# A change to a kernel

A Trainium2 kernel in raw Bass. Each change is traced through the code before it is run; then its result is given, and at the end why.

## The inputs

The reference program's inputs, by name, type and shape:

~~~text
x: float32 [128, 64, 128]
ctx_1024: float32 [128, 64, 128]
L0_attn_Wq: float32 [128, 128]
L0_attn_Wk: float32 [128, 128]
L0_attn_Wv: float32 [128, 128]
L0_attn_Wo: float32 [128, 128]
L0_attn_omega: float32 [128, 64]
L0_attn_W1: float32 [128, 512]
L0_attn_b1: float32 [512]
L0_attn_W2: float32 [512, 128]
L0_attn_b2: float32 [128]
L0_attn_gamma: float32 [128]
L0_attn_beta: float32 [128]
L0_xattn_Wq: float32 [128, 128]
L0_xattn_Wk: float32 [128, 128]
L0_xattn_Wv: float32 [128, 128]
L0_ffn_wf: float32 [128, 128]
L0_ffn_uf: float32 [128, 128]
L0_ffn_bf: float32 [128]
L0_ffn_wi: float32 [128, 128]
L0_ffn_ui: float32 [128, 128]
L0_ffn_bi: float32 [128]
L0_ffn_wc: float32 [128, 128]
L0_ffn_uc: float32 [128, 128]
L0_ffn_bc: float32 [128]
L0_ffn_wo: float32 [128, 128]
L0_ffn_uo: float32 [128, 128]
L0_ffn_bo: float32 [128]
L0_ffn_in_c: float32 [128]
~~~

## The kernel

This version passes the check below. Parts that the changes do not touch are left out, as marked.

~~~python
from contextlib import ExitStack
import numpy as np
# ... lines 3 to 8 stand in the diff
AX = mybir.AxisListType
P = 128
SEQS, SEQ, D = 128, 64, 128
TOKENS = SEQS * SEQ
T = 2
BT = T * P
NB = TOKENS // BT
STEPS = BT // SEQ
HEADS, DH, M = 2, 64, 128
FC = 4
VW = D + 1
# ... lines 20 to 24 left out
GAMMA, THETA, SCALE_BASE = 0.96875, 10000.0, 512.0
# ... lines 26 to 31 left out
def offsets(cols):
    at, where = 0, {}
    for name, n in cols:
        where[name] = (at, at + n)
        at += n
    return where, at
def program(nc, x_rows, x_cols, ctx_cols, weights, bias_rows, consts, out):
    wat, wn = offsets(W_COLS)
    cat, cn = offsets(C_COLS)
    LAST = NB + 3
    LOOP0 = 4
    def live(b):
        return not isinstance(b, int) or 0 <= b < NB
    def nth(b, per, k):
        return b * per + k
    with ExitStack() as ctx:
        def sb(name, shape, dt=F32):
            return ctx.enter_context(nc.sbuf_tensor(name, shape, dt))
        def sem(name):
            return ctx.enter_context(nc.semaphore(name))
        wts = sb("wts", [P, wn])
        con = sb("con", [P, cn])
        bias_in = sb("bias_in", [3, 4 * D])
        bias_rest = sb("bias_rest", [3, 4 * D])
# ... lines 56 to 80 stand in the diff
        z_max = sb("z_max", [P, T, 4])
        z_bias = sb("z_bias", [P, T, 4])
        feat = sb("feat", [P, T, 4 * M])
        featT = sb("featT", [P, T, 4 * P])
        values = sb("values", [P, T, HEADS, VW])
        attn_w = sb("attn_w", [P, T, HEADS * P])
        den = sb("den", [P, T, HEADS])
# ... lines 88 to 98 stand in the diff
        k_c = sb("k_c", [P, BT])
        k_s = sb("k_s", [P, BT])
        kT = sb("kT", [P, BT])
        rv = sb("rv_tok", [P, T, D])
        ret_w = sb("ret_w", [P, T, P])
# ... lines 104 to 109 stand in the diff
        rstd = [sb(f"rstd{n}", [P, T]) for n in range(3)]
        wait_slot = sb("wait_slot", [P, 1])
        state = sb("state", [P, SEQ])
        gates = sb("gates", [P, 3, SEQ])
        keep = sb("keep", [P, SEQ])
        gain = sb("gain", [P, SEQ])
        x2_all = sb("x2_all", [P, TOKENS])
        zo_all = sb("zo_all", [P, TOKENS])
        state2 = sb("state2", [P, 2, SEQ])
        add_row = sb("add_row", [P, D])
        e_in = sb("e_in", [P, 2, GT * D])
        e_h = sb("e_h", [P, 2, GT * D])
        e_s = sb("e_s", [P, 2, GT * D])
        e_o = sb("e_o", [P, 2, GT * D])
        e_st = sb("e_st", [P, 2, GT, 6])
# ... lines 125 to 132 stand in the diff
        RSC, Y, ASC, ROUT, K, V = bank[5], bank[3], bank[6], bank[7], bank[2], bank[4]
        NUM, X1_T, X2_T = [bank[5], bank[6]], bank[3], bank[7]
        w_in, xT_in, xa_in, xb_in, ctx_in = (sem(n) for n in ("w_in", "xT_in", "xa_in", "xb_in", "ctx_in"))
        prep_mm, prep_dve, prep_pool, prep_chain = (sem(n) for n in ("prep_mm", "prep_dve", "prep_pool", "prep_chain"))
        (proj_mm, gatex_mm, zo_mm, step_mm, norm_T, q_mm, hid_mm, feat_T, rsc_mm, y_mm, asc_mm,
# ... lines 138 to 154 stand in the diff
        f_out1 = sem("f_out1")
        stored = [f_out, f_out1]
        block = ctx.enter_context(nc.Block())
        @block.sync
        def _(sp):
            sp.dma_start(wts[:], weights).then_inc(w_in, 16)
            sp.dma_start(con[:], consts).then_inc(w_in, 16)
            sp.dma_start(bias_in[:], bias_rows).then_inc(w_in, 16)
            def step(j):
# ... lines 164 to 170 stand in the diff
                    b = j - 1
                    if live(b - 1):
                        sp.wait_ge(u_v, nth(b - 1, T, T))
                    sp.dma_start(x_attn[:].rearrange("p t d -> p (t d)"),
                                 x_rows[bass.ds(b, 1), :, :].rearrange("o p n -> (o p) n")
                                 ).then_inc(xa_in, 16)
                if live(j - 2):
                    b = j - 2
                    if live(b - 1):
                        sp.wait_ge(xb_p, nth(b - 1, 1, 1))
                    sp.dma_start(x_mlp[:].rearrange("p t d -> p (t d)"),
                                 x_rows[bass.ds(b, 1), :, :].rearrange("o p n -> (o p) n")
                                 ).then_inc(xb_in, 16)
                    if live(b - 1):
                        sp.wait_ge(v_mm, nth(b - 1, 1, 1))
                    sp.dma_start(ctxT[:], ctx_cols[bass.ds(b, 1), :, :].rearrange("o p n -> (o p) n")
                                 ).then_inc(ctx_in, 16)
# ... lines 188 to 193 left out
            def store(g, odd):
                sp.wait_ge(f_o, g + 1)
                sp.dma_start(out[bass.ds(g, 1), :, :].rearrange("o p n -> (o p) n"),
                             e_o[:, odd, :]).then_inc(stored[odd], 16)
            with sp.Fori(0, NG - 1, 2) as g:
                store(g, 0)
                store(g + 1, 1)
            for odd in range(2):
                sp.wait_ge(stored[odd], 16 * (NG // 2))
        @block.tensor
        def _(pe):
            pe.wait_ge(w_in, 48)
            for h in range(HEADS):
                r = slice(DH * h, DH * h + DH)
                pe.matmul(bank[2 + h][:, 0:P], w("aq_T")[r, :], w("omega_T")[r, :], start=True, stop=True)
# ... lines 209 to 252 stand in the diff
                for t in range(T):
                    mm = pe.transpose(dst[:, t * P:(t + 1) * P], src[:, t, :], ident)
                mm.then_inc(done, 1)
            def body(i):
                if live(i):
                    front(i, 0)
# ... lines 259 to 283 stand in the diff
                    step(i - 3, 1)
                if live(i):
                    for t in range(T):
                        pe.wait_ge(exp_a, nth(i, T, t + 1))
                        for j in range(4):
# ... lines 289 to 294 stand in the diff
                    if live(i):
                        pe.wait_ge(sq_a, nth(i, T, 2))
                        pe.wait_ge(val_a, nth(i, T, 2))
                    for t in range(T):
# ... lines 299 to 311 stand in the diff
                        for h in range(HEADS):
                            at = (t * HEADS + h) * P
# ... lines 314 to 321 stand in the diff
                    for t in range(T):
# ... lines 323 to 332 stand in the diff
                    mm.then_inc(v_mm, 1)
                if live(i):
                    pe.wait_ge(aw_v, nth(i, 1, 1))
                    pe.wait_ge(val_a, nth(i, T, T))
                    for t in range(T):
                        for h in range(HEADS):
                            mm = pe.matmul(NUM[t][:, h * VW:(h + 1) * VW], attn_w[:, t, h * P:(h + 1) * P],
                                           values[:, t, h, :], start=True, stop=True)
                        mm.then_inc(num_mm, 1)
                if live(i - 1):
                    pe.wait_ge(x1_v, nth(i - 1, 1, 1))
                    turn(X1_T, x1, x1_T)
                if live(i - 3):
                    step(i - 3, 3)
                if live(i - 2):
                    pe.wait_ge(x2_v, nth(i - 2, 1, 1))
                    turn(X2_T, x2, x2_T)
            for i in range(LOOP0):
                body(i)
            with pe.Fori(LOOP0, NB) as i:
                body(i)
# ... lines 354 to 360 stand in the diff
        def _(act):
            act.wait_ge(w_in, 48)
            act.wait_ge(prep_dve, 1)
            def squares(b, t):
                act.wait_ge(proj_mm, nth(b, T, t + 1))
                act.activation(qk_sq[:, t, :], VQ[t][:, 2 * P:4 * P], ACT.Square).then_inc(sq_a, 1)
                if live(b - 1):
                    act.wait_ge(num_mm, nth(b - 1, T, t + 1))
                act.activation(values[:, t, :, 0:D], VQ[t][:, 0:2 * P].rearrange("p (h d) -> p h d", h=HEADS),
                               ACT.Copy).then_inc(val_a, 1)
            def features(b, t):
                act.wait_ge(bias_v, nth(b, T, t + 1))
                for j in range(4):
                    ins = act.activation(feat[:, t, j * M:(j + 1) * M], Z[t][:, j * P:(j + 1) * P], ACT.Exp,
                                         bias=z_bias[:, t, j:j + 1])
# ... lines 376 to 403 stand in the diff
                    for t in range(T):
# ... lines 405 to 427 stand in the diff
                if not first:
                    act.wait_ge(f_s, g - 1)
                act.activation(e_h[:, odd, :], e_in[:, odd, :], ACT.Tanh).then_inc(f_tanh, 1)
            last(0, 0, True)
            last(1, 1, True)
            with act.Fori(2, NG - 1, 2) as g:
# ... lines 434 to 436 left out
        def _(dve):
            for t in range(T):
                nc.vector.memset(values[:, t, :, D:VW], 1.0)
            dve.memset(ones3[:], 1.0)
            dve.memset(minus_half[:], -0.5)
# ... lines 442 to 452 stand in the diff
            dve.wait_ge(prep_chain, 2)
            dve.tensor_copy(bias_piece[:, 1, :], bias_rest[:]).then_inc(prep_chain, 1)
            dve.wait_ge(prep_chain, 3)
            dve.tensor_tensor(bias_rest[:], bias_rest[:], bias_piece[:, 1, :], ALU.subtract).then_inc(prep_chain, 1)
            dve.wait_ge(prep_chain, 4)
            dve.tensor_copy(bias_piece[:, 2, :], bias_rest[:]).then_inc(prep_chain, 1)
            dve.wait_ge(prep_chain, 5)
            pick = c("part")[0:3, :]
            dve.tensor_scalar(bias_sum[:], bias_piece[:, 0, :], pick[:, 0:1], None, ALU.mult).then_inc(prep_chain, 1)
            dve.wait_ge(prep_chain, 6)
            dve.scalar_tensor_tensor(bias_sum[:], bias_piece[:, 1, :], pick[:, 1:2], bias_sum[:], ALU.mult,
                                     ALU.add).then_inc(prep_chain, 1)
            dve.wait_ge(prep_chain, 7)
            dve.scalar_tensor_tensor(bias_sum[:], bias_piece[:, 2, :], pick[:, 2:3], bias_sum[:], ALU.mult,
                                     ALU.add).then_inc(prep_chain, 1)
            dve.wait_ge(prep_chain, 8)
            dve.tensor_scalar(bias_parts[:, 0:2 * D], bias_sum[:, 0:2 * D], 0.5, None, ALU.mult)
            dve.tensor_copy(bias_parts[:, 2 * D:4 * D], bias_sum[:, 2 * D:4 * D])
# ... lines 471 to 485 stand in the diff
                dve.tensor_reduce(z_top[:, t, :], Z[t][:].rearrange("p (j m) -> p j m", j=4), AX.X, ALU.max)
                dve.wait_ge(sq_a, nth(b, T, t + 1))
                dve.tensor_reduce(sq_sum[:, t, :], qk_sq[:, t, :].rearrange("p (j d) -> p j d", j=4), AX.X,
                                  ALU.add).then_inc(top_v, 1)
                half_scale2 = -0.5 * float(DH) ** -0.5
                dve.wait_ge(top_v, nth(b, T, t + 1))
                dve.scalar_tensor_tensor(z_max[:, t, :], sq_sum[:, t, :], half_scale2, z_top[:, t, :],
                                         ALU.mult, ALU.add).then_inc(max_v, 1)
                dve.wait_ge(max_v, nth(b, T, t + 1))
                dve.scalar_tensor_tensor(z_bias[:, t, :], sq_sum[:, t, :], half_scale2, z_max[:, t, :],
                                         ALU.mult, ALU.subtract).then_inc(bias_v, 1)
            def cell(b, k):
                dve.wait_ge(tanh_a, nth(b, STEPS, k + 1))
                dve.scalar_tensor_tensor(keep[:], gates[:, 0, :], 1.0, state[:], ALU.add, ALU.mult)
                dve.scalar_tensor_tensor(gain[:], gates[:, 1, :], 1.0, gates[:, 2, :], ALU.add,
                                         ALU.mult).then_inc(parts_v, 1)
                dve.wait_ge(parts_v, nth(b, STEPS, k + 1))
                dve.scalar_tensor_tensor(state[:], keep[:], 0.5, gain[:], ALU.mult, ALU.add).then_inc(state_v, 1)
            def stats(n, src, b):
                for t in range(T):
                    ins = dve.bn_stats(st[n][:, t, :], src[:, t, :])
# ... lines 507 to 512 left out
            def normalise(n, dst, src, b, done):
                dve.wait_ge(rs_p[n], nth(b, 1, 1))
                for t in range(T):
                    ins = dve.tensor_scalar(dst[:, t, :], src[:, t, :], mv[n][:, t, 0:1], rstd[n][:, t:t + 1],
                                            ALU.subtract, ALU.mult)
# ... lines 518 to 523 stand in the diff
                if live(i - 1):
                    normalise(0, u_n, u, i - 1, un_v)
                if live(i - 3):
# ... lines 527 to 548 stand in the diff
                    dve.tensor_tensor(s1[:].rearrange("p t d -> p (t d)"), Y[:, 0:BT],
# ... lines 550 to 569 stand in the diff
                    dve.tensor_tensor(k_c[:].rearrange(three_dims, s=STEPS), K[:, 0:BT].rearrange(three_dims, s=STEPS),
                                      turned("k_cos"), ALU.mult)
                    dve.tensor_tensor(k_s[:].rearrange(three_dims, s=STEPS),
                                      K[:, BT:2 * BT].rearrange(three_dims, s=STEPS),
                                      turned("k_sin"), ALU.mult).then_inc(kmul_v, 1)
                if live(i - 2):
                    if live(i - 3):
                        dve.wait_ge(keep_p, nth(i - 3, 1, 1))
                    normalise(2, x2, s2, i - 2, x2_v)
                if live(i):
                    dve.wait_ge(xa_in, nth(i, 16, 16))
                    for t in range(T):
                        dve.wait_ge(num_mm, nth(i, T, t + 1))
                        sums = NUM[t][:, 0:HEADS * VW].rearrange("p (h n) -> p h n", h=HEADS)[:, :, D]
                        dve.tensor_scalar(den[:, t, :], sums, FEAT_EPS, None, ALU.add).then_inc(den_v, 1)
                        dve.wait_ge(den_v, nth(i, T, t + 1))
                        dve.reciprocal(rden[:, t, :], den[:, t, :]).then_inc(rden_v, 1)
                        dve.wait_ge(rden_v, nth(i, T, t + 1))
                        dve.scalar_tensor_tensor(u[:, t, :], NUM[t][:, 0:D], rden[:, t, 0:1], x_attn[:, t, :],
                                                 ALU.mult, ALU.add).then_inc(u0_v, 1)
                        dve.wait_ge(u0_v, nth(i, T, t + 1))
                        dve.scalar_tensor_tensor(u[:, t, :], NUM[t][:, VW:VW + D], rden[:, t, 1:2], u[:, t, :],
# ... lines 592 to 600 stand in the diff
                body(i)
            for i in range(NB, LAST):
                body(i)
            dve.wait_ge(state_v, STEPS * NB + 1)
            for n in range(2):
                dve.tensor_copy(state2[:, n, :], state[:]).then_inc(f_st2, 1)
            dve.wait_ge(f_add_mm, 1)
            dve.tensor_copy(add_row[:], bank[2][:, 0:D]).then_inc(f_add, 1)
            def summed(g, odd, first):
# ... lines 610 to 612 left out
                dve.tensor_tensor(e_s[:, odd, :], x2_all[:, bass.ds(g * (GT * D), GT * D)], e_h[:, odd, :],
                                  ALU.add).then_inc(f_s, 1)
# ... lines 615 to 623 left out
            def scaled(g, odd, first):
# ... lines 625 to 627 left out
                for t in range(GT):
                    r = slice(t * D, (t + 1) * D)
                    ins = dve.tensor_scalar(e_o[:, odd, r], e_s[:, odd, r], e_mv[:, odd, t, 0:1],
                                            e_rs[:, odd, t:t + 1], ALU.subtract, ALU.mult)
# ... lines 632 to 637 left out
            with dve.Fori(2, NG - 3, 2) as g:
# ... lines 639 to 641 left out
                scaled(g + 1, 1, False)
            summed(NG - 1, 1, False)
            scaled(NG - 2, 0, False)
            scaled(NG - 1, 1, False)
# ... lines 646 to 654 stand in the diff
            def root(n, b):
                pool.wait_ge(mv_v[n], nth(b, 1, 1))
# ... lines 657 to 663 stand in the diff
                    if live(b - 1):
                        pool.wait_ge(s1_v, nth(b - 1, 1, 1))
                    pool.tensor_tensor(x_mlp_b[:], x_mlp[:], w("b2").unsqueeze(1).broadcast_to([P, T, D]),
                                       ALU.add).then_inc(xb_p, 1)
                if live(i - 2):
# ... lines 669 to 691 stand in the diff
            def enter(g, odd, first):
                if not first:
                    pool.wait_ge(f_tanh, g - 1)
                pool.tensor_tensor(e_in[:, odd, :].rearrange("p (t d) -> p t d", t=GT),
                                   zo_all[:, bass.ds(g * (GT * D), GT * D)].rearrange("p (t d) -> p t d", t=GT),
                                   add_row[:].unsqueeze(1).broadcast_to([P, GT, D]), ALU.add).then_inc(f_in, 1)
            def rooted(g, odd):
                pool.wait_ge(f_mv, g + 1)
                pool.tensor_tensor(e_ve[:, odd, :], e_mv[:, odd, :, 1], ln_eps[:, 1, :], ALU.add).then_inc(f_ve, 1)
# ... lines 701 to 704 left out
            with pool.Fori(0, NG - 3, 2) as g:
# ... lines 706 to 711 left out
def tables():
    f = np.float32
    pos = np.arange(SEQ, dtype=f)
    half = D // 2
    vec = (np.arange(0, D, 2, dtype=f) + f(0.4 * D)) / f(1.4 * D)
    scale = vec[None, :] ** (pos / f(SCALE_BASE))[:, None]
# ... lines 718 to 731 left out
def kernel(**inputs):
# ... lines 733 to 738 left out
    pack = {
# ... lines 740 to 743 left out
        "beta": a["L0_attn_beta"][:, None], "b2": np.tile(a["L0_attn_b2"][None, :], (P, 1)),
# ... lines 745 to 765 left out
~~~

## The check

Each version is built for the chip and then run in the instruction-level simulator with its race detector on. The run must end, and the outputs must be finite and agree with the reference within bounds. A version can fail by a data race, a semaphore race, a deadlock, NaN or inf, wrong values, a read of memory that it has not written, or a refusal by the build. The simulator fills memory that was never written with NaN and refuses most reads of bytes that still belong to an earlier tile.

## Change 1, to the kernel above

~~~diff
--- before.py
+++ after.py
@@ -3,6 +3,7 @@
 import concourse.bass as bass
 from concourse import mybir
 F32 = mybir.dt.float32
+F32R = mybir.dt.float32r
 BF16 = mybir.dt.bfloat16
 ALU = mybir.AluOpType
 ACT = mybir.ActivationFunctionType
@@ -56,25 +57,34 @@
         bias_sum = sb("bias_sum", [3, 4 * D])
         bias_piece = sb("bias_piece", [3, 3, 4 * D], BF16)
         bias_parts = sb("bias_parts", [3, 4 * D], BF16)
-        ones3 = sb("ones3", [3, P], BF16)
-        front_w = sb("front_w", [P, 8 * P])
-        rq_rot = sb("rq_rot", [P, D])
-        rk_rot = sb("rk_rot", [P, D])
-        gate_w = sb("gate_w", [P, 3, D])
+        ones3 = sb("ones3", [3, BT], BF16)
+        split_at, split_n = offsets([("front", 8 * P),
+                                     ("w1", FC * P), ("rq", D), ("rq_rot", D), ("rk", D), ("rk_rot", D),
+                                     ("gate_w", 3 * D)])
+        sw = sb("sw", [P, split_n])
+        sw_hi = sb("sw_hi", [P, split_n], F32R)
+        sw_lo = sb("sw_lo", [P, split_n], F32R)
+        b1 = sb("b1_beta", [P, FC])
         gate_u = sb("gate_u", [P, 3, D])
         out_u = sb("out_u", [P, D])
         ln_eps = sb("ln_eps", [P, 2, 4])
         minus_half = sb("minus_half", [P, 4])
         def w(name):
             return wts[:, wat[name][0]:wat[name][1]]
+        def s(name, of):
+            return of[:, split_at[name][0]:split_at[name][1]]
         def c(name):
             return con[:, cat[name][0]:cat[name][1]]
         ident = c("ident")
         xT = sb("xT", [P, BT])
+        x_hi = sb("x_hi", [P, BT], F32R)
+        x_lo = sb("x_lo", [P, BT], F32R)
         x_attn = sb("x_attn", [P, T, D])
         x_mlp = sb("x_mlp", [P, T, D])
         x_mlp_b = sb("x_mlp_b", [P, T, D])
         ctxT = sb("ctxT", [P, BT])
+        ctx_hi = sb("ctx_hi", [P, BT], F32R)
+        ctx_lo = sb("ctx_lo", [P, BT], F32R)
         qk_sq = sb("qk_sq", [P, T, 2 * D])
         z_top = sb("z_top", [P, T, 4])
         sq_sum = sb("sq_sum", [P, T, 4])
@@ -88,11 +98,14 @@
         rden = sb("rden", [P, T, HEADS])
         u = sb("u", [P, T, D])
         u_n = sb("u_n", [P, T, D])
-        hT = sb("hT", [P, BT])
+        n_hi = sb("n_hi", [P, BT], F32R)
+        n_lo = sb("n_lo", [P, BT], F32R)
         hidden = sb("hidden", [P, FC, BT])
         s1 = sb("s1", [P, T, D])
         x1 = sb("x1", [P, T, D])
         x1T = sb("x1T", [P, BT])
+        x1_hi = sb("x1_hi", [P, BT], F32R)
+        x1_lo = sb("x1_lo", [P, BT], F32R)
         q_c = sb("q_c", [P, BT])
         q_s = sb("q_s", [P, BT])
         qT = sb("qT", [P, BT])
@@ -104,6 +117,8 @@
         s2 = sb("s2", [P, T, D])
         x2 = sb("x2", [P, T, D])
         x2T = sb("x2T", [P, BT])
+        x2_hi = sb("x2_hi", [P, BT], F32R)
+        x2_lo = sb("x2_lo", [P, BT], F32R)
         st = [sb(f"st{n}", [P, T, 6]) for n in range(3)]
         mv = [sb(f"mv{n}", [P, T, 2]) for n in range(3)]
         ve = [sb(f"ve{n}", [P, T]) for n in range(3)]
@@ -125,8 +140,8 @@
         e_mv = sb("e_mv", [P, 2, GT, 2])
         e_ve = sb("e_ve", [P, 2, GT])
         e_rs = sb("e_rs", [P, 2, GT])
-        bank = [ctx.enter_context(nc.psum_tensor(f"bank{n}", [P, 512], F32)) for n in range(8)]
-        GATE = [bank[0], bank[1]]
+        GATE = ctx.enter_context(nc.psum_tensor("gate_banks", [P, 1024], F32))
+        bank = [None, None] + [ctx.enter_context(nc.psum_tensor(f"bank{n}", [P, 512], F32)) for n in range(2, 8)]
         Z = [bank[2], bank[4]]
         VQ = [bank[3], bank[5]]
         ZO, NORM_T, Q, HID, FEAT_T = bank[7], bank[6], bank[3], [bank[6], bank[7]], [bank[2], bank[4]]
@@ -138,17 +153,21 @@
          rout_mm, k_mm, v_mm, num_mm, x1_T, x2_T) = (sem(n) for n in (
              "proj_mm", "gatex_mm", "zo_mm", "step_mm", "norm_T", "q_mm", "hid_mm", "feat_T",
              "rsc_mm", "y_mm", "asc_mm", "rout_mm", "k_mm", "v_mm", "num_mm", "x1_T", "x2_T"))
-        sq_a, val_a, exp_a, hT_a, hid_a, featT_a, v_a, x1T_a, x2T_a, tanh_a = (sem(n) for n in (
-            "sq_a", "val_a", "exp_a", "hT_a", "hid_a", "featT_a", "v_a", "x1T_a", "x2T_a", "tanh_a"))
+        (xhi_a, chi_a, sq_a, val_a, exp_a, nhi_a, hid_a, featT_a, v_a, x1T_a, x1hi_a, x2T_a, x2hi_a,
+         tanh_a) = (sem(n) for n in (
+             "xhi_a", "chi_a", "sq_a", "val_a", "exp_a", "nhi_a", "hid_a", "featT_a", "v_a", "x1T_a",
+             "x1hi_a", "x2T_a", "x2hi_a", "tanh_a"))
         (top_v, max_v, bias_v, zo_v, parts_v, state_v, un_v, qmul_v, rw_v, s1_v, aw_v, s2_v, x1_v,
-         kmul_v, den_v, rden_v, u0_v, u_v, x2_v) = (sem(n) for n in (
+         kmul_v, den_v, rden_v, u0_v, u_v, x2_v, nlo_v, x2lo_v) = (sem(n) for n in (
              "top_v", "max_v", "bias_v", "zo_v", "parts_v", "state_v", "un_v", "qmul_v", "rw_v",
-             "s1_v", "aw_v", "s2_v", "x1_v", "kmul_v", "den_v", "rden_v", "u0_v", "u_v", "x2_v"))
+             "s1_v", "aw_v", "s2_v", "x1_v", "kmul_v", "den_v", "rden_v", "u0_v", "u_v", "x2_v",
+             "nlo_v", "x2lo_v"))
         st_v = [sem(f"st{n}_v") for n in range(3)]
         mv_v = [sem(f"mv{n}_v") for n in range(3)]
         ve_p = [sem(f"ve{n}_p") for n in range(3)]
         rs_p = [sem(f"rs{n}_p") for n in range(3)]
-        q_p, k_p, xb_p, keep_p = (sem(n) for n in ("q_p", "k_p", "xb_p", "keep_p"))
+        q_p, k_p, xb_p, keep_p, xlo_p, clo_p, x1lo_p = (sem(n) for n in (
+            "q_p", "k_p", "xb_p", "keep_p", "xlo_p", "clo_p", "x1lo_p"))
         (f_st2, f_add_mm, f_add, f_in, f_tanh, f_s, f_st, f_mv, f_ve, f_rs, f_o, f_out) = (sem(n) for n in (
             "f_st2", "f_add_mm", "f_add", "f_in", "f_tanh", "f_s", "f_st", "f_mv", "f_ve", "f_rs",
             "f_o", "f_out"))
@@ -164,7 +183,7 @@
                 if live(j):
                     b = j
                     if live(b - 1):
-                        sp.wait_ge(proj_mm, nth(b - 1, T, T))
+                        sp.wait_ge(xlo_p, nth(b - 1, 1, 1))
                     sp.dma_start(xT[:], x_cols[bass.ds(b, 1), :, :].rearrange("o p n -> (o p) n")
                                  ).then_inc(xT_in, 16)
                 if live(j - 1):
@@ -209,44 +228,51 @@
                 pe.matmul(bank[2 + h][:, P:2 * P], w("ak_T")[r, :], w("omega_T")[r, :], start=True, stop=True)
                 pe.matmul(bank[2 + h][:, 2 * P:3 * P], w("av_T")[r, :], w("ao")[r, :],
                           start=True, stop=True).then_inc(prep_mm, 1)
+            for f in range(FC):
+                mm = pe.matmul(bank[4][:, f:f + 1], w("w1")[:, f * P:(f + 1) * P], w("beta"), start=True, stop=True)
+            mm.then_inc(prep_mm, 1)
             pe.wait_ge(prep_dve, 1)
             pe.wait_ge(prep_pool, 1)
+            def three(dst, lhs_lo, lhs_hi, rhs_lo, rhs_hi, start=True):
+                pe.matmul(dst, lhs_lo, rhs_hi, start=start, stop=False, skip_group_check=not start)
+                pe.matmul(dst, lhs_hi, rhs_lo, start=False, stop=False, skip_group_check=not start)
+                return pe.matmul(dst, lhs_hi, rhs_hi, start=False, stop=True, skip_group_check=not start)
             def front(b, t):
                 if t == 0:
-                    pe.wait_ge(xT_in, nth(b, 16, 16))
+                    pe.wait_ge(xhi_a, nth(b, 1, 1))
+                    pe.wait_ge(xlo_p, nth(b, 1, 1))
                 if live(b - 2) and t == 0:
                     pe.wait_ge(kmul_v, nth(b - 2, 1, 1))
-                if live(b - 2) and t == 0:
-                    pe.wait_ge(x1T_a, nth(b - 2, 1, 1))
+                    pe.wait_ge(x1hi_a, nth(b - 2, 1, 1))
                 if live(b - 2) and t == 1:
                     pe.wait_ge(v_a, nth(b - 2, 1, 1))
                 if live(b - 1) and t == 1:
                     pe.wait_ge(u_v, nth(b - 1, T, 1))
-                tile = xT[:, t * P:(t + 1) * P]
-                pe.matmul(Z[t][:], tile, front_w[:, 0:512], start=True, stop=True)
-                pe.matmul(VQ[t][:], tile, front_w[:, 512:1024], start=True, stop=True).then_inc(proj_mm, 1)
+                r = slice(t * P, (t + 1) * P)
+                w_lo, w_hi = s("front", sw_lo), s("front", sw_hi)
+                three(Z[t][:], x_lo[:, r], x_hi[:, r], w_lo[:, 0:512], w_hi[:, 0:512])
+                three(VQ[t][:], x_lo[:, r], x_hi[:, r], w_lo[:, 512:1024], w_hi[:, 512:1024]).then_inc(proj_mm, 1)
             def gates_x(b):
                 pe.wait_ge(x2T_a, nth(b, 1, 1))
+                pe.wait_ge(x2lo_v, nth(b, 1, 1))
                 if live(b - 1):
                     pe.wait_ge(tanh_a, nth(b - 1, STEPS, STEPS))
-                for t in range(T):
-                    for g in range(3):
-                        pe.matmul(GATE[t][:, g * P:(g + 1) * P], bias_parts[:, g * D:(g + 1) * D], ones3[:],
-                                  start=(g == 0), stop=False, skip_group_check=True)
-                    for g in range(3):
-                        mm = pe.matmul(GATE[t][:, g * P:(g + 1) * P], gate_w[:, g, :],
-                                       x2T[:, t * P:(t + 1) * P], start=False, stop=False,
-                                       skip_group_check=True)
+                for g in range(3):
+                    pe.matmul(GATE[:, g * BT:(g + 1) * BT], bias_parts[:, g * D:(g + 1) * D], ones3[:],
+                              start=(g != 1), stop=False, skip_group_check=True)
+                for g in range(3):
+                    r = slice(g * D, (g + 1) * D)
+                    three(GATE[:, g * BT:(g + 1) * BT], s("gate_w", sw_lo)[:, r], s("gate_w", sw_hi)[:, r],
+                          x2_lo[:], x2_hi[:], start=False)
                 for t in range(T):
                     mm = pe.matmul(ZO[:, t * P:(t + 1) * P], x2T[:, t * P:(t + 1) * P], w("wo"),
                                    start=True, stop=True)
                 mm.then_inc(zo_mm, 1)
             def step(b, k):
                 pe.wait_ge(state_v, nth(b, STEPS, k + 1))
-                t, half = k // 2, k % 2
                 for g in range(3):
-                    at = g * P + half * SEQ
-                    mm = pe.matmul(GATE[t][:, at:at + SEQ], gate_u[:, g, :], state[:],
+                    at = g * BT + k * SEQ
+                    mm = pe.matmul(GATE[:, at:at + SEQ], gate_u[:, g, :], state[:],
                                    start=False, stop=True, skip_group_check=True)
                 mm.then_inc(step_mm, 1)
             def turn(dst, src, done):
@@ -259,25 +285,28 @@
                 if live(i - 3):
                     gates_x(i - 3)
                     step(i - 3, 0)
-                if live(i):
-                    front(i, 1)
                 if live(i - 1):
                     pe.wait_ge(un_v, nth(i - 1, 1, 1))
                     turn(NORM_T, u_n, norm_T)
-                if live(i - 2):
-                    pe.wait_ge(x1T_a, nth(i - 2, 1, 1))
+                if live(i):
+                    front(i, 1)
+                if live(i - 2):
+                    pe.wait_ge(x1lo_p, nth(i - 2, 1, 1))
                     if live(i):
                         pe.wait_ge(sq_a, nth(i, T, 1))
                         pe.wait_ge(val_a, nth(i, T, 1))
-                    pe.matmul(Q[:, 0:BT], w("rq"), x1T[:], start=True, stop=True)
-                    pe.matmul(Q[:, BT:2 * BT], rq_rot[:], x1T[:], start=True, stop=True).then_inc(q_mm, 1)
-                if live(i - 1):
-                    pe.wait_ge(hT_a, nth(i - 1, 1, 1))
+                    three(Q[:, 0:BT], s("rq", sw_lo), s("rq", sw_hi), x1_lo[:], x1_hi[:])
+                    three(Q[:, BT:2 * BT], s("rq_rot", sw_lo), s("rq_rot", sw_hi), x1_lo[:],
+                          x1_hi[:]).then_inc(q_mm, 1)
+                if live(i - 1):
+                    pe.wait_ge(nhi_a, nth(i - 1, 1, 1))
+                    pe.wait_ge(nlo_v, nth(i - 1, 1, 1))
                     if live(i - 3):
                         pe.wait_ge(zo_v, nth(i - 3, 1, 1))
                     for f in range(FC):
-                        mm = pe.matmul(HID[f // 2][:, (f % 2) * BT:(f % 2 + 1) * BT],
-                                       w("w1")[:, f * P:(f + 1) * P], hT[:], start=True, stop=True)
+                        r = slice(f * P, (f + 1) * P)
+                        mm = three(HID[f // 2][:, (f % 2) * BT:(f % 2 + 1) * BT], s("w1", sw_lo)[:, r],
+                                   s("w1", sw_hi)[:, r], n_lo[:], n_hi[:])
                         if f % 2 == 1:
                             mm.then_inc(hid_mm, 1)
                 if live(i - 3):
@@ -289,6 +318,15 @@
                             mm = pe.transpose(FEAT_T[t][:, j * P:(j + 1) * P],
                                               feat[:, t, j * M:(j + 1) * M], ident)
                         mm.then_inc(feat_T, 1)
+                if live(i - 1):
+                    pe.wait_ge(hid_a, nth(i - 1, FC, FC))
+                    if live(i - 2):
+                        pe.wait_ge(qmul_v, nth(i - 2, 1, 1))
+                    for t in range(T):
+                        for f in range(FC):
+                            mm = pe.matmul(Y[:, t * P:(t + 1) * P], hidden[:, f, t * P:(t + 1) * P],
+                                           w("w2")[:, f * P:(f + 1) * P], start=(f == 0), stop=(f == FC - 1))
+                    mm.then_inc(y_mm, 1)
                 if live(i - 2):
                     pe.wait_ge(q_p, nth(i - 2, 1, 1))
                     pe.wait_ge(k_p, nth(i - 2, 1, 1))
@@ -299,13 +337,6 @@
                         r = slice(t * P, (t + 1) * P)
                         mm = pe.matmul(RSC[:, r], kT[:, r], qT[:, r], start=True, stop=True)
                     mm.then_inc(rsc_mm, 1)
-                if live(i - 1):
-                    pe.wait_ge(hid_a, nth(i - 1, FC, FC))
-                    for t in range(T):
-                        for f in range(FC):
-                            mm = pe.matmul(Y[:, t * P:(t + 1) * P], hidden[:, f, t * P:(t + 1) * P],
-                                           w("w2")[:, f * P:(f + 1) * P], start=(f == 0), stop=(f == FC - 1))
-                    mm.then_inc(y_mm, 1)
                 if live(i):
                     pe.wait_ge(featT_a, nth(i, T, T))
                     for t in range(T):
@@ -314,8 +345,6 @@
                             mm = pe.matmul(ASC[:, at:at + P], featT[:, t, (HEADS + h) * P:(HEADS + h + 1) * P],
                                            featT[:, t, h * P:(h + 1) * P], start=True, stop=True)
                     mm.then_inc(asc_mm, 1)
-                if live(i - 3):
-                    step(i - 3, 2)
                 if live(i - 2):
                     pe.wait_ge(rw_v, nth(i - 2, 1, 1))
                     pe.wait_ge(v_a, nth(i - 2, 1, 1))
@@ -323,10 +352,14 @@
                         mm = pe.matmul(ROUT[:, t * P:(t + 1) * P], ret_w[:, t, :], rv[:, t, :],
                                        start=True, stop=True)
                     mm.then_inc(rout_mm, 1)
-                if live(i - 1):
-                    pe.wait_ge(ctx_in, nth(i - 1, 16, 16))
-                    pe.matmul(K[:, 0:BT], w("rk"), ctxT[:], start=True, stop=True)
-                    pe.matmul(K[:, BT:2 * BT], rk_rot[:], ctxT[:], start=True, stop=True).then_inc(k_mm, 1)
+                if live(i - 3):
+                    step(i - 3, 2)
+                if live(i - 1):
+                    pe.wait_ge(chi_a, nth(i - 1, 1, 1))
+                    pe.wait_ge(clo_p, nth(i - 1, 1, 1))
+                    three(K[:, 0:BT], s("rk", sw_lo), s("rk", sw_hi), ctx_lo[:], ctx_hi[:])
+                    three(K[:, BT:2 * BT], s("rk_rot", sw_lo), s("rk_rot", sw_hi), ctx_lo[:],
+                          ctx_hi[:]).then_inc(k_mm, 1)
                     for t in range(T):
                         mm = pe.matmul(V[:, t * P:(t + 1) * P], ctxT[:, t * P:(t + 1) * P], w("rv"),
                                        start=True, stop=True)
@@ -354,7 +387,7 @@
             for i in range(NB, LAST):
                 body(i)
             pe.wait_ge(f_st2, 2)
-            pe.matmul(bank[2][:, 0:D], ones3[:], bias_parts[:, 3 * D:4 * D], start=True, stop=False)
+            pe.matmul(bank[2][:, 0:D], ones3[:, 0:P], bias_parts[:, 3 * D:4 * D], start=True, stop=False)
             pe.matmul(bank[2][:, 0:D], state2[:].rearrange("p a b -> p (a b)"), out_u[:],
                       start=False, stop=True).then_inc(f_add_mm, 1)
         @block.scalar
@@ -376,28 +409,33 @@
                 ins.then_inc(exp_a, 1)
             def tanh(b, k):
                 act.wait_ge(step_mm, nth(b, STEPS, k + 1))
-                view = GATE[k // 2][:, 0:3 * P].rearrange("p (g n) -> p g n", g=3)
-                act.activation(gates[:], view[:, :, (k % 2) * SEQ:(k % 2 + 1) * SEQ], ACT.Tanh).then_inc(tanh_a, 1)
+                view = GATE[:, 0:3 * BT].rearrange("p (g n) -> p g n", g=3)
+                act.activation(gates[:], view[:, :, k * SEQ:(k + 1) * SEQ], ACT.Tanh).then_inc(tanh_a, 1)
+            def x_part(b):
+                act.wait_ge(xT_in, nth(b, 16, 16))
+                if live(b - 1):
+                    act.wait_ge(proj_mm, nth(b - 1, T, T))
+                act.activation(x_hi[:], xT[:], ACT.Copy).then_inc(xhi_a, 1)
             def body(i):
+                if isinstance(i, int) and i == 0:
+                    x_part(0)
                 if live(i):
                     squares(i, 0)
                     features(i, 0)
                 if live(i - 3):
                     tanh(i - 3, 0)
+                if live(i - 1):
+                    act.wait_ge(norm_T, nth(i - 1, 1, 1))
+                    act.activation(n_hi[:], NORM_T[:, 0:BT], ACT.Copy).then_inc(nhi_a, 1)
                 if live(i):
                     squares(i, 1)
-                if live(i - 1):
-                    act.wait_ge(norm_T, nth(i - 1, 1, 1))
-                    act.activation(hT[:], NORM_T[:, 0:BT], ACT.Identity, bias=w("beta"),
-                                   scale=w("gamma")).then_inc(hT_a, 1)
-                if live(i):
                     features(i, 1)
                 if live(i - 1):
                     for f in range(FC):
                         if f % 2 == 0:
                             act.wait_ge(hid_mm, nth(i - 1, 2, f // 2 + 1))
                         act.activation(hidden[:, f, :], HID[f // 2][:, (f % 2) * BT:(f % 2 + 1) * BT], ACT.Relu,
-                                       bias=w("b1")[:, f:f + 1]).then_inc(hid_a, 1)
+                                       bias=b1[:, f:f + 1]).then_inc(hid_a, 1)
                 if live(i - 3):
                     tanh(i - 3, 1)
                 if live(i):
@@ -405,23 +443,32 @@
                         act.wait_ge(feat_T, nth(i, T, t + 1))
                         act.activation(featT[:, t, :], FEAT_T[t][:], ACT.Copy, bias=FEAT_EPS,
                                        scale=float(M) ** -0.5).then_inc(featT_a, 1)
+                if live(i - 1):
+                    act.wait_ge(ctx_in, nth(i - 1, 16, 16))
+                    if live(i - 2):
+                        act.wait_ge(k_mm, nth(i - 2, 1, 1))
+                    act.activation(ctx_hi[:], ctxT[:], ACT.Copy).then_inc(chi_a, 1)
                 if live(i - 3):
                     tanh(i - 3, 2)
+                if not (isinstance(i, int) and not live(i + 1)):
+                    x_part(i + 1)
                 if live(i - 1):
                     act.wait_ge(v_mm, nth(i - 1, 1, 1))
                     act.activation(rv[:].rearrange("p t d -> p (t d)"), V[:, 0:BT], ACT.Copy).then_inc(v_a, 1)
                     act.wait_ge(x1_T, nth(i - 1, 1, 1))
                     act.activation(x1T[:], X1_T[:, 0:BT], ACT.Copy).then_inc(x1T_a, 1)
+                    act.activation(x1_hi[:], X1_T[:, 0:BT], ACT.Copy).then_inc(x1hi_a, 1)
                 if live(i - 3):
                     tanh(i - 3, 3)
                 if live(i - 2):
                     act.wait_ge(x2_T, nth(i - 2, 1, 1))
                     act.activation(x2T[:], X2_T[:, 0:BT], ACT.Copy).then_inc(x2T_a, 1)
+                    act.activation(x2_hi[:], X2_T[:, 0:BT], ACT.Copy).then_inc(x2hi_a, 1)
             for i in range(LOOP0):
                 body(i)
-            with act.Fori(LOOP0, NB) as i:
-                body(i)
-            for i in range(NB, LAST):
+            with act.Fori(LOOP0, NB - 1) as i:
+                body(i)
+            for i in range(NB - 1, LAST):
                 body(i)
             def last(g, odd, first):
                 act.wait_ge(f_in, g + 1)
@@ -442,11 +489,15 @@
             dve.memset(ln_eps[:, 0, :], ATTN_LN_EPS)
             dve.memset(ln_eps[:, 1, :], LN_EPS)
             dve.wait_ge(w_in, 48)
-            for src, dst in (("rq", rq_rot), ("rk", rk_rot)):
-                s = w(src).rearrange("p (n two) -> p n two", two=2)
-                d = dst[:].rearrange("p (n two) -> p n two", two=2)
-                dve.tensor_scalar(d[:, :, 0], s[:, :, 1], -1.0, None, ALU.mult)
-                dve.tensor_copy(d[:, :, 1], s[:, :, 0])
+            for name in ("rq", "rk"):
+                src = w(name).rearrange("p (n two) -> p n two", two=2)
+                dst = s(name + "_rot", sw).rearrange("p (n two) -> p n two", two=2)
+                dve.tensor_scalar(dst[:, :, 0], src[:, :, 1], -1.0, None, ALU.mult)
+                dve.tensor_copy(dst[:, :, 1], src[:, :, 0])
+                dve.tensor_copy(s(name, sw), w(name))
+            dve.tensor_scalar(s("w1", sw), w("w1"), w("gamma"), None, ALU.mult)
+            for g, name in enumerate(("wf", "wi", "wc")):
+                dve.tensor_scalar(s("gate_w", sw)[:, g * D:(g + 1) * D], w(name), 0.5 if g < 2 else 1.0, None, ALU.mult)
             dve.tensor_copy(bias_piece[:, 0, :], bias_in[:]).then_inc(prep_chain, 1)
             dve.wait_ge(prep_chain, 1)
             dve.tensor_tensor(bias_rest[:], bias_in[:], bias_piece[:, 0, :], ALU.subtract).then_inc(prep_chain, 1)
@@ -471,15 +522,21 @@
             dve.memset(state[:], 2.0).then_inc(prep_chain, 1)
             dve.wait_ge(prep_chain, 9)
             dve.tensor_scalar(state[:], state[:], w("c0"), None, ALU.mult).then_inc(state_v, 1)
-            dve.wait_ge(prep_mm, HEADS)
+            dve.wait_ge(prep_mm, HEADS + 1)
+            fw = s("front", sw)
             for h in range(HEADS):
                 r = slice(h * P, (h + 1) * P)
-                dve.tensor_scalar(front_w[:, 0:2 * P][:, r], bank[2 + h][:, 0:P], float(DH) ** -0.25, None, ALU.mult)
-                dve.tensor_scalar(front_w[:, 2 * P:4 * P][:, r], bank[2 + h][:, P:2 * P], float(DH) ** -0.25,
+                dve.tensor_scalar(fw[:, 0:2 * P][:, r], bank[2 + h][:, 0:P], float(DH) ** -0.25, None, ALU.mult)
+                dve.tensor_scalar(fw[:, 2 * P:4 * P][:, r], bank[2 + h][:, P:2 * P], float(DH) ** -0.25,
                                   None, ALU.mult)
-                dve.tensor_copy(front_w[:, 4 * P:6 * P][:, r], bank[2 + h][:, 2 * P:3 * P])
-            dve.tensor_copy(front_w[:, 6 * P:7 * P], w("aq"))
-            dve.tensor_copy(front_w[:, 7 * P:8 * P], w("ak")).then_inc(prep_dve, 1)
+                dve.tensor_copy(fw[:, 4 * P:6 * P][:, r], bank[2 + h][:, 2 * P:3 * P])
+            dve.tensor_tensor(b1[:], bank[4][:, 0:FC], w("b1"), ALU.add)
+            dve.tensor_copy(fw[:, 6 * P:7 * P], w("aq"))
+            dve.tensor_copy(fw[:, 7 * P:8 * P], w("ak")).then_inc(prep_chain, 1)
+            dve.wait_ge(prep_chain, 10)
+            dve.tensor_copy(sw_hi[:], sw[:]).then_inc(prep_chain, 1)
+            dve.wait_ge(prep_chain, 11)
+            dve.tensor_tensor(sw_lo[:], sw[:], sw_hi[:].bitcast(F32), ALU.subtract).then_inc(prep_dve, 1)
             dve.wait_ge(prep_pool, 1)
             def z_shift(b, t):
                 dve.wait_ge(proj_mm, nth(b, T, t + 1))
@@ -518,6 +575,7 @@
                 ins.then_inc(done, 1)
             def turned(table):
                 return c(table).unsqueeze(1).broadcast_to([P, STEPS, SEQ])
+            three_dims = "p (s n) -> p s n"
             def body(i):
                 if live(i):
                     z_shift(i, 0)
@@ -527,22 +585,20 @@
                     dve.wait_ge(zo_mm, nth(i - 3, 1, 1))
                     dve.tensor_copy(zo_all[:, bass.ds((i - 3) * BT, BT)], ZO[:, 0:BT]).then_inc(zo_v, 1)
                     cell(i - 3, 0)
+                if live(i - 1):
+                    dve.wait_ge(nhi_a, nth(i - 1, 1, 1))
+                    dve.tensor_tensor(n_lo[:], NORM_T[:, 0:BT], n_hi[:].bitcast(F32), ALU.subtract).then_inc(nlo_v, 1)
                 if live(i):
                     z_shift(i, 1)
                 if live(i - 2):
                     dve.wait_ge(q_mm, nth(i - 2, 1, 1))
-                    three = "p (s n) -> p s n"
-                    dve.tensor_tensor(q_c[:].rearrange(three, s=STEPS), Q[:, 0:BT].rearrange(three, s=STEPS),
+                    dve.tensor_tensor(q_c[:].rearrange(three_dims, s=STEPS), Q[:, 0:BT].rearrange(three_dims, s=STEPS),
                                       turned("q_cos"), ALU.mult)
-                    dve.tensor_tensor(q_s[:].rearrange(three, s=STEPS), Q[:, BT:2 * BT].rearrange(three, s=STEPS),
+                    dve.tensor_tensor(q_s[:].rearrange(three_dims, s=STEPS),
+                                      Q[:, BT:2 * BT].rearrange(three_dims, s=STEPS),
                                       turned("q_sin"), ALU.mult).then_inc(qmul_v, 1)
                 if live(i - 3):
                     cell(i - 3, 1)
-                if live(i - 2):
-                    dve.wait_ge(rsc_mm, nth(i - 2, 1, 1))
-                    dve.tensor_tensor(ret_w[:], RSC[:, 0:BT].rearrange("p (t n) -> p t n", t=T),
-                                      c("decay").unsqueeze(1).broadcast_to([P, T, P]),
-                                      ALU.mult).then_inc(rw_v, 1)
                 if live(i - 1):
                     dve.wait_ge(y_mm, nth(i - 1, 1, 1))
                     dve.wait_ge(xb_p, nth(i - 1, 1, 1))
@@ -550,20 +606,25 @@
                                       x_mlp_b[:].rearrange("p t d -> p (t d)"), ALU.add).then_inc(s1_v, 1)
                     dve.wait_ge(s1_v, nth(i - 1, 1, 1))
                     stats(1, s1, i - 1)
+                if live(i - 2):
+                    dve.wait_ge(rsc_mm, nth(i - 2, 1, 1))
+                    dve.tensor_tensor(ret_w[:], RSC[:, 0:BT].rearrange("p (t n) -> p t n", t=T),
+                                      c("decay").unsqueeze(1).broadcast_to([P, T, P]),
+                                      ALU.mult).then_inc(rw_v, 1)
                 if live(i):
                     dve.wait_ge(asc_mm, nth(i, 1, 1))
                     dve.tensor_tensor(attn_w[:].rearrange("p t (h n) -> p (t h) n", h=HEADS),
                                       ASC[:].rearrange("p (j n) -> p j n", j=T * HEADS),
                                       c("causal").unsqueeze(1).broadcast_to([P, T * HEADS, P]),
                                       ALU.mult).then_inc(aw_v, 1)
-                if live(i - 3):
-                    cell(i - 3, 2)
                 if live(i - 2):
                     dve.wait_ge(rout_mm, nth(i - 2, 1, 1))
                     dve.tensor_tensor(s2[:].rearrange("p t d -> p (t d)"), ROUT[:, 0:BT],
                                       x1[:].rearrange("p t d -> p (t d)"), ALU.add).then_inc(s2_v, 1)
                     dve.wait_ge(s2_v, nth(i - 2, 1, 1))
                     stats(2, s2, i - 2)
+                if live(i - 3):
+                    cell(i - 3, 2)
                 if live(i - 1):
                     normalise(1, x1, s1, i - 1, x1_v)
                     dve.wait_ge(k_mm, nth(i - 1, 1, 1))
@@ -592,9 +653,11 @@
                                                  ALU.mult, ALU.add).then_inc(u_v, 1)
                     dve.wait_ge(u_v, nth(i, T, T))
                     stats(0, u, i)
+                if live(i - 2):
+                    dve.wait_ge(x2hi_a, nth(i - 2, 1, 1))
+                    dve.tensor_tensor(x2_lo[:], x2T[:], x2_hi[:].bitcast(F32), ALU.subtract).then_inc(x2lo_v, 1)
                 if live(i - 3):
                     cell(i - 3, 3)
-            three_dims = "p (s n) -> p s n"
             for i in range(LOOP0):
                 body(i)
             with dve.Fori(LOOP0, NB) as i:
@@ -646,9 +709,8 @@
         @block.gpsimd
         def _(pool):
             pool.wait_ge(w_in, 48)
-            for g, (wn_, un_) in enumerate((("wf", "uf"), ("wi", "ui"), ("wc", "uc"))):
+            for g, un_ in enumerate(("uf", "ui", "uc")):
                 half = 0.5 if g < 2 else 1.0
-                pool.tensor_scalar(gate_w[:, g, :], w(wn_), half, 1.0, ALU.mult, ALU.mult)
                 pool.tensor_scalar(gate_u[:, g, :], w(un_), 0.5 * half, 1.0, ALU.mult, ALU.mult)
             pool.tensor_scalar(out_u[:], w("uo"), 0.5, 1.0, ALU.mult, ALU.mult).then_inc(prep_pool, 1)
             pool.wait_ge(prep_dve, 1)
@@ -657,7 +719,12 @@
                 pool.tensor_tensor(ve[n][:], mv[n][:, :, 1], ln_eps[:, min(n, 1), 0:T], ALU.add).then_inc(ve_p[n], 1)
                 pool.wait_ge(ve_p[n], nth(b, 1, 1))
                 pool.tensor_tensor(rstd[n][:], ve[n][:], minus_half[:, 0:T], ALU.pow).then_inc(rs_p[n], 1)
+            def x_part(b):
+                pool.wait_ge(xhi_a, nth(b, 1, 1))
+                pool.tensor_tensor(x_lo[:], xT[:], x_hi[:].bitcast(F32), ALU.subtract).then_inc(xlo_p, 1)
             def body(i):
+                if isinstance(i, int) and i == 0:
+                    x_part(0)
                 if live(i - 1):
                     b = i - 1
                     pool.wait_ge(xb_in, nth(b, 16, 16))
@@ -669,23 +736,30 @@
                     pool.wait_ge(qmul_v, nth(i - 2, 1, 1))
                     pool.tensor_tensor(qT[:], q_c[:], q_s[:], ALU.add).then_inc(q_p, 1)
                 if live(i - 1):
+                    pool.wait_ge(chi_a, nth(i - 1, 1, 1))
+                    pool.tensor_tensor(ctx_lo[:], ctxT[:], ctx_hi[:].bitcast(F32), ALU.subtract).then_inc(clo_p, 1)
                     root(1, i - 1)
                 if live(i - 2):
                     root(2, i - 2)
                 if live(i - 1):
                     pool.wait_ge(kmul_v, nth(i - 1, 1, 1))
                     pool.tensor_tensor(kT[:], k_c[:], k_s[:], ALU.add).then_inc(k_p, 1)
+                if not (isinstance(i, int) and not live(i + 1)):
+                    x_part(i + 1)
+                if live(i - 1):
+                    pool.wait_ge(x1hi_a, nth(i - 1, 1, 1))
+                    pool.tensor_tensor(x1_lo[:], x1T[:], x1_hi[:].bitcast(F32), ALU.subtract).then_inc(x1lo_p, 1)
+                if live(i):
+                    root(0, i)
                 if live(i - 2):
                     pool.wait_ge(x2_v, nth(i - 2, 1, 1))
                     pool.tensor_copy(x2_all[:, bass.ds((i - 2) * BT, BT)],
                                      x2[:].rearrange("p t d -> p (t d)")).then_inc(keep_p, 1)
-                if live(i):
-                    root(0, i)
             for i in range(LOOP0):
                 body(i)
-            with pool.Fori(LOOP0, NB) as i:
-                body(i)
-            for i in range(NB, LAST):
+            with pool.Fori(LOOP0, NB - 1) as i:
+                body(i)
+            for i in range(NB - 1, LAST):
                 body(i)
             pool.wait_ge(f_add, 1)
             pool.wait_ge(zo_v, NB)
~~~

### Trace

1. Hunks in order.
- `F32R` is added. `sw`, `sw_hi` and `sw_lo` `[P, 2432]` replace `front_w`, `rq_rot`, `rk_rot` and `gate_w`. `ones3` widens to BT, and `b1` is new.
- Hi/lo pairs appear for x, ctx, n, x1 and x2; `hT` goes.
- `GATE` becomes one PSUM tensor over two banks.
- Semaphores `xhi_a, chi_a, nhi_a, x1hi_a, x2hi_a, nlo_v, x2lo_v, xlo_p, clo_p, x1lo_p` are added.
- SP: `xT` now waits on `xlo_p`.
- PE: w1·beta prep, `three`, new gate layout; `turn(NORM_T)` moves before `front(i, 1)`, Y before RSC, step 2 after ROUT.
- ACT: hi copies and `x_part`. DVE: prep and lo parts, with s1 and s2 moved earlier. Pool: lo parts, `root(0)` before the keep copy. ACT and Pool loops end at NB-1.

2. Space. `split_n` = 1024+512+512+384 = 2432 columns, 29184 bytes for three copies, less 6656 removed. Ten pairs members add 10240, less `hT`'s 1024. `ln_eps[:, 1, :]` paired with GT columns gives GT = 4, so the e_ tiles take 16 KiB; `x2_all` and `zo_all` take 64 KiB. The widths of `wts` and `con` are left out. About 20 weight blocks give roughly 190 KiB in all against 208, so no near miss shows.

3. Prep. Does `prep_chain` reach 10 correctly? The bias chain gives 8, the state memset 9, and the last `fw` copy 10. `dve.wait_ge(prep_chain, 10)` precedes the read of `sw`, and 11 precedes the read of `sw_hi`. All pieces of `sw` (1024 + w1 + four rotary blocks + three gates) are written earlier on the same engine. `prep_mm` counts 2 for heads plus 1 for bank 4, matching `HEADS + 1`. PE waits `prep_dve` before reusing banks 2 to 4. The bias folds correctly: W1ᵀ(γn+β)+b1 equals (γW1)ᵀn + (W1ᵀβ+b1). ACT reads `b1` only after `prep_dve`, whose producer follows it on DVE.

4. Gate banks. Columns 0..255 and 256..511 are in bank 0, 512..767 in bank 1. `start=(g != 1)` clears bank 0 once and bank 1 once; g=1 finds clear bits and overwrites. Does a later start wipe a partial? g=2's start touches only bank 1, and everything after has start=False. The Trainium skill's PSUM page gives exactly this rule. `step` at `g*BT + k*64` stays inside one bank: the largest is 512+192+64=768. The tanh view spans two banks on a read; the advanced details page says trn2 allows one instruction to read several PSUM banks. Step k+1 waits on `state_v`, which follows `tanh_a` k, so PE and ACT never share the banks at once. `gates_x(b)` waits on all four tanhs of b-1.

5. x path. ACT `x_part(b)` waits `xT_in` 16(b+1) and `proj_mm` 2b, then writes `x_hi`. Pool waits `xhi_a` b+1 and writes `x_lo`. Is `x_lo` overwritten while PE reads it? `xhi_a` b+1 implies `proj_mm` 2b, so no. Is `x_hi` overwritten under Pool? `front` waits `xlo_p`, so `proj_mm` implies Pool's read ended. DMA of `xT` b waits `xlo_p` b, which implies both readers of b-1 finished. Trips: body 0 runs x_part(0) and x_part(1); body 30 runs x_part(31); body 31 is peeled and skips. Fori 4..30 is right for NB=32.

6. ctx. `ctx_hi(b)` waits `ctx_in` and `k_mm(b-1)`. Pool's `ctx_lo(b)` follows `chi_a`. The V matmul lost its direct `ctx_in` wait, but `chi_a` carries it. Refill of `ctxT` waits `v_mm`, which follows `chi_a` and `clo_p`. Closed.

7. NORM_T, bank 6. It is written after `un_v(i-1)`, hence after DVE read NUM[1]. ACT reads, then DVE waits `nhi_a` and reads, so two readers do not collide. HID[0] waits `nhi_a` and `nlo_v`. `n_hi` is rewritten after ACT's own wait on the previous `hid_mm`; `n_lo` inherits that through `nhi_a`. DVE's `n_lo` takes one PSUM and one SBUF input, which is legal.

8. Bank 3 with Y moved. Q(i-2) shares it; the new `qmul_v` wait closes that. At i=1 there is no Q: could Y(0) overwrite VQ[0] of block 1? Y waits `hid_a` 4, and ACT issues `squares(1, 0)` and `squares(1, 1)` before `hidden`; ACT is a strict FIFO, and the hidden increments follow. X1_T is read twice by ACT, and `front(b, 0)` waits `x1hi_a(b-2)`, the second read. Closed.

9. Banks 5 and 7. RSC still waits both VQ reads, and NUM waits `aw_v`, which DVE issues after the RSC read. ROUT still follows Y's `hid_a` wait, so HID[1] is finished. ZO waits `x2T_a` and `x2lo_v`; the latter implies `x2hi_a`, so both ACT reads of bank 7 ended. In bank 2, K(i-1) follows the `k_p(i-2)` wait, so it also holds at i=NB.

10. x1 and x2 buffers. Is `x1T(b)` overwritten while Pool reads b-1? ACT waits `x1_T(b)`; PE passed `x1lo_p(b-1)` earlier in that body. `x1_hi` and `x1_lo` have the same chain. `x2T(b+1)` waits `x2_T`, issued after `gates_x(b)`, which waited `x2lo_v(b)`. `x2_lo` reads SBUF `x2T` after the later `x2hi_a`. The first `gates_x` is body 3, after body 2 wrote all three.

11. Deadlock, middle body i. DVE waits `x2hi_a(i-2)` before cell 3. ACT needs tanh 3, which needs step 3, which needs cell 2, already issued. ACT's `n_hi` before `squares(i, 1)` needs `norm_T`, which PE now issues before `front(i, 1)` from DVE's earlier `un_v`. DVE's s1 wait needs HID and Y; PE's step 1 in between needs cell 0, and feat_T needs features done before it. ROUT precedes step 2 on PE, and s2 precedes cell 2 on DVE: consistent. Pool's `ctx_lo` precedes `root(1)`, whose stats need Y, while K comes later. Pool's `x_part(i+1)` needs ACT after tanh 2 and `xT_in(i+1)`, whose DMA waits only `xlo_p(i)`. `root(0, i)` follows `x1_lo`, which needs X1_T; that follows NUM and does not need `root(0)`. No cycle appears.

12. Operand rules and names. Both `three` operands are F32R, each written through an F32R output by ACT, DVE or Pool; reads for subtraction use `bitcast(F32)`. Pool's inputs are all SBUF. Widths are 256 or 512, at most one bank. The string `three` became `three_dims`, defined before its use, and DVE's former local `s` is gone, so neither shadows the helpers. The three products keep all but lo·lo, so accuracy should hold; the Trainium skill does not give F32R's rounding.

13. Weighing. No fault stands. The riskiest new access is Y(i-1) writing bank 3 ahead of RSC, closed by `pe.wait_ge(qmul_v, nth(i - 2, 1, 1))` and, at i=1, by `hid_a`. The residual risk is a builder rule on F32R or the two-bank tensor. The forecast is a pass.

Verdict before the run: it passes the check (chance of passing: 84 in 100).

### Result

The version passed the check.

## Why change 1 passed

A near version failed with a data race:

~~~text
PsumBankConflict: PSUM bank conflict (core 0): PE WRITE(bank3) and the earlier DVE READ(bank3) both use PSUM bank 3, partitions 0-31, and nothing orders them: the earlier instruction is DVE instruction #109 and engine PE is only synchronized with DVE instructions through #107.
Prior Instruction I-1419 : DVE TensorTensor out=[dt.float32@q_s_set:[[256, 128], [1, 256]]] in=[dt.float32@bank3_set+256:[[512, 128], [1, 256]], dt.float32@con_set+448:[[643, 128], [0, 4], [1, 64]]] op=AluOpType.mult  update:S[qmul_v]++1
[cut]
~~~

From that version to this one:

~~~diff
--- before.py
+++ after.py
@@ -321,4 +321,6 @@
                 if live(i - 1):
                     pe.wait_ge(hid_a, nth(i - 1, FC, FC))
+                    if live(i - 2):
+                        pe.wait_ge(qmul_v, nth(i - 2, 1, 1))
                     for t in range(T):
                         for f in range(FC):
@@ -461,6 +463,6 @@
                 if live(i - 2):
                     act.wait_ge(x2_T, nth(i - 2, 1, 1))
+                    act.activation(x2T[:], X2_T[:, 0:BT], ACT.Copy).then_inc(x2T_a, 1)
                     act.activation(x2_hi[:], X2_T[:, 0:BT], ACT.Copy).then_inc(x2hi_a, 1)
-                    act.activation(x2T[:], X2_T[:, 0:BT], ACT.Copy).then_inc(x2T_a, 1)
             for i in range(LOOP0):
                 body(i)
@@ -654,5 +656,5 @@
                 if live(i - 2):
                     dve.wait_ge(x2hi_a, nth(i - 2, 1, 1))
-                    dve.tensor_tensor(x2_lo[:], X2_T[:, 0:BT], x2_hi[:].bitcast(F32), ALU.subtract).then_inc(x2lo_v, 1)
+                    dve.tensor_tensor(x2_lo[:], x2T[:], x2_hi[:].bitcast(F32), ALU.subtract).then_inc(x2lo_v, 1)
                 if live(i - 3):
                     cell(i - 3, 3)
~~~

The fragile place is bank 3, shared by `VQ[0]`, `Q`, `Y` and `X1_T`. The old kernel issued Y(i-1) after RSC(i-2). RSC waits `q_p`; Pool raises it only after waiting `qmul_v`, which the DVE increments on its last read of `Q`. That protected Y indirectly.

The change moves Y ahead of that wait. Its `hid_a` wait covers ACT's work but not DVE's read of `Q`. The line that restores the order is `pe.wait_ge(qmul_v, nth(i - 2, 1, 1))`.

The near version lacks it. Its message names the earlier instruction: a DVE multiply writing `q_s` from bank 3, columns 256 on, carrying `qmul_v`. It is #109, while PE is synchronised with DVE only through #107. The PE write is not printed; it is likely the first `Y` matmul. The other two hunks exchange the `x2T` and `x2_hi` copies and take `x2_lo` from SBUF. They concern bank 7 and do not touch this pair.

The message gives the checker's rule: two engines on one bank and the same partitions must be ordered. The Trainium skill's PSUM page says such an overlap raises a hardware error on the chip, even between reads. The near version was not run on a chip.

The trace in hindsight. The forecast was right. Step 8 decided it: "Q(i-2) shares it; the new `qmul_v` wait closes that", and step 13 ranks this as the riskiest access. The recounts hold: 2432 columns, 29184 bytes for three copies, `prep_mm` 3, gate columns up to 768, `x_part` up to block 31. Step 2's "roughly 190 KiB" rested on left-out widths, and step 12's accuracy claim was a guess. The pass settles both for the checker, along with the builder's acceptance of the F32R operands and the two-bank `GATE`.

To carry over. When a PE block is moved ahead of another in program order, list the waits that stood between its old and new place, and check each reader of its PSUM bank on other engines for a wait it used to inherit, as Y inherited `qmul_v` through `q_p`.
